# A change to a kernel

A Trainium2 kernel in raw Bass. Each change is traced through the code before it is run; then its result is given, and at the end why.

## The inputs

From the reference program:

~~~python
kernel_name = 'mk_conv_seq_d2_conv_nchw32_r4_f5168c'
~~~

The reference program's inputs, by name, type and shape:

~~~text
x: float32 [16, 32, 32, 32]
L0_conv_w1: float32 [32, 32, 3, 3]
L0_conv_b1: float32 [32]
L0_conv_w2: float32 [32, 64, 3, 3]
L0_conv_b2: float32 [32]
L0_conv_w3: float32 [32, 96, 3, 3]
L0_conv_b3: float32 [32]
L0_conv_w4: float32 [32, 128, 3, 3]
L0_conv_b4: float32 [32]
L0_conv_w5: float32 [32, 160, 3, 3]
L0_conv_b5: float32 [32]
L0_conv_w6: float32 [32, 160, 3, 3]
L0_conv_b6: float32 [32]
L0_conv_H: float32 [32, 32]
L1_conv_w1: float32 [192, 32, 1, 1]
L1_conv_w2: float32 [192, 1, 3, 3]
L1_conv_w3: float32 [32, 192, 1, 1]
~~~

## The kernel

This version passes the check below. Parts that the changes do not touch are left out, as marked.

~~~python
import numpy as np
import concourse.bass as bass
from concourse import mybir
from contextlib import ExitStack
F32 = mybir.dt.float32
F32R = mybir.dt.float32r
F16 = mybir.dt.float16
BF16 = mybir.dt.bfloat16
ALU = mybir.AluOpType
ACT = mybir.ActivationFunctionType
AX = mybir.AxisListType
B, C, S = 16, 32, 32
PX = S * S
NP = 128
PAIRS = B // 2
BATCH = 4
NB = B // BATCH
PLANES = 192
NG = PLANES // C
NT = NG * NB
QMAX = 7.0
SMALL = 1e-8
MAGIC = 12582912.0
IN_BF16 = MAGIC + 0x4340
ZERO = 192.0
HALF = 512
GRANT = 4
MADE = 12
# ... lines 29 to 37 left out
CUT = 386
SLOT = 3 * CUT
assert SLOT >= BATCH * FIELD
W1 = NG * NP
W3 = 2 * W1
WX = W3 + NG * 16
W2 = WX + NG * 9
# ... lines 45 to 47 left out
def fields_phase(keep, batch, m, q):
    pi, pl = q // 2, q % 2
    two = keep.fields[32 * q:32 * q + 32, batch, FIELD * m:FIELD * (m + 2)]
# ... lines 51 to 53 left out
def dense_block(nc, block, semaphore, x_res, x_pads, x_mix, w_conv, bias, w_mix, h_cols, h_rows, b6, w_int, ident_in, keep):
    with ExitStack() as ctx:
        def sb(name, shape, dt=F32):
            return ctx.enter_context(nc.sbuf_tensor(name, shape, dt))
# ... lines 58 to 69 left out
        w2_sum = sb("w2_sum", [NP, NG])
# ... lines 71 to 83 left out
        sums_ps = ctx.enter_context(nc.psum_tensor("sums_ps", [NP, 4, HALF], F32))
# ... lines 85 to 106 left out
        s3_done, st_done, sum_done = sem("s3_done"), sem("st_done"), sem("sum_done")
# ... lines 108 to 112 left out
        def steps(eng, step):
# ... lines 114 to 116 left out
            with eng.Fori(0, 2) as k:
# ... lines 118 to 123 left out
        def conv_sums(s, u):
            return (mix_ps if is_first(s) else sums_ps)[:, 2 * u:2 * u + 2]
        def own_sum(s, u, f):
            return conv_sums(s, u)[64:NP, (f - 1) // 2, :]
        def side_sums(s, u, f):
            if f == 4:
                return conv_sums(s, u)[:, 0, :]
            return sums_ps[:, 2 * u + 1, :] if is_first(s) else mix_ps[:, u, :]
        def banks(p, u):
            return sums_ps if not u and is_before_last(p) else mix_ps
# ... lines 134 to 143 left out
        def mixed(p, u):
            at = 0 if is_before_last(p) else PX // 4 * u
            return banks(p, u)[0:96, :, at:at + PX // 4] if is_before_last(p) else mix_ps[0:96, :, at:at + PX // 4]
# ... lines 147 to 149 left out
        def _(sp):
# ... lines 151 to 178 left out
            sp.dma_start(bias_sb[:], bias).then_inc(c_in, 16)
# ... lines 180 to 186 left out
            def step(s, odd, batch):
# ... lines 188 to 214 left out
                sp.wait_ge(mx_done, p + GRANT)
# ... lines 216 to 218 left out
        def _(pool):
            nc.gpsimd.memset(keep.magic[:], IN_BF16).then_inc(keep.made, 1)
            nc.gpsimd.memset(keep.fields[:], 0.0).then_inc(fields_zeroed, 1)
            nc.gpsimd.memset(keep.minus_zero[:], -ZERO).then_inc(keep.made, 1)
            nc.gpsimd.memset(keep.zero_pt[:], ZERO).then_inc(keep.made, 1)
            nc.gpsimd.memset(keep.c2_most[:], 0.0).then_inc(keep.made, 1)
            pool.wait_ge(w_quantised, 1)
            w_q = keep.w_q
            for g in range(NG):
                pool.wait_ge(own_ready[1], (2 + g // 3) * 3 + 1)
                values = w_q[:, W3:WX].rearrange("p (g t) -> p g t", t=16)[:, g, :]
                nc.gpsimd.tensor_tensor(
                    out=keep.diag[:, g], in0=keep.blocks[:].unsqueeze(1).broadcast_to([NP, 16, C]),
                    in1=values.unsqueeze(2).broadcast_to([NP, 16, C]), op=ALU.mult).then_inc(keep.made, 1)
            w3 = w_q[:, W1:W3].rearrange("p (g m) -> p g m", m=NP)
            pool.wait_ge(own_ready[1], 4 * 3 + 1)
            for half in (0, 64):
                nc.gpsimd.tensor_copy(keep.w3_swap[:, :, half:half + 64], w3[:, :, 64 - half:NP - half])\
                    .then_inc(keep.made, 1)
        @block.scalar
        def _(act):
            def relu(s, f, u):
# ... lines 241 to 249 left out
                nc.scalar.activation(r[u][:], by_rows(conv_sums(s, u)[0:64, (f - 1) // 2, :]),
                                     ACT.Relu, bias=bias_sb[0:64, f - 1:f]).then_inc(relu_done[u], 1)
            def take_part(s, f, u):
# ... lines 253 to 261 left out
                nc.scalar.activation(part[u][:], by_rows(own_sum(s, u, f)),
                                     ACT.Identity, bias=bias_sb[64:NP, f - 1:f]).then_inc(part_out[u], 1)
            def high_2(s, u):
                act.wait_ge(added[u], s * 2 + 1)
                nc.scalar.activation(own(2, u, 0), part[u][:], ACT.Relu).then_inc(high2_done[u], 1)
# ... lines 267 to 271 left out
            def high_f(s, u):
# ... lines 273 to 277 left out
                nc.scalar.activation(F_hl[u][:, 0], F[u][:], ACT.Relu).then_inc(f_hi[u], 1)
            def high_4(s, u):
# ... lines 280 to 282 left out
                for h in range(2):
                    k = slice(32 * h, 32 * h + 32)
                    last = nc.scalar.activation(X4[u][k, h], part[u][k].rearrange("p a b l -> p (a b l)"), ACT.Relu)
                last.then_inc(x4_hi[u], 1)
            def copy_4(u):
                for h in range(2):
                    k = slice(32 * h, 32 * h + 32)
                    last = nc.scalar.activation(X4[u][64:96, h], part[u][k].rearrange("p a b l -> p (a b l)"),
                                                ACT.Relu)
                last.then_inc(x4_copied[u], 1)
            def take_mix(p, u, groups=range(8)):
                n = p * 2 + u
                act.wait_ge(s1_done, p + GRANT)
# ... lines 296 to 361 left out
            act.wait_ge(sum_done, 2 * PAIRS - 2)
            for q in range(4):
                nc.scalar.activation(fields_phase(keep, NB - 1, 0, q), values_phase(keep, NB - 1, 0, q), ACT.Copy)
            act.wait_ge(sum_done, 2 * PAIRS)
            for q in range(4):
                last = nc.scalar.activation(fields_phase(keep, NB - 1, 2, q), values_phase(keep, NB - 1, 2, q),
                                            ACT.Copy)
            last.then_inc(keep.last_fields, 1)
        @block.vector
        def _(dve):
            for free in (zt_done, st_done, mx_done):
                dve.sem_inc(free, GRANT)
# ... lines 374 to 381 left out
            def split_2(s, u):
                dve.wait_ge(high2_done[u], s + 1)
                for b in range(2):
                    last = nc.vector.scalar_tensor_tensor(
                        out=own(2, u, 1)[:, :, b, :], in0=part[u][:, :, b, :], scalar=0.0,
                        in1=own(2, u, 0)[:, :, b, :].bitcast(F32), op0=ALU.max, op1=ALU.subtract)
                last.then_inc(own_ready[u], 1)
# ... lines 389 to 410 left out
            def low_4(s, u):
                dve.wait_ge(x4_hi[u], s + 1)
                for h in range(2):
                    k, low = slice(32 * h, 32 * h + 32), slice(32 - 32 * h, 64 - 32 * h)
                    last = nc.vector.scalar_tensor_tensor(
                        out=X4[u][low, h], in0=part[u][k].rearrange("p a b l -> p (a b l)"), scalar=0.0,
                        in1=X4[u][k, h].bitcast(F32), op0=ALU.max, op1=ALU.subtract)
                last.then_inc(x4_lo[u], 1)
            def turn_s1(p, u):
                n = p * 2 + u
                dve.wait_ge(s1_done, p + (1 + GRANT + (u if is_before_last(p) else 0)))
                dve.wait_ge(s3_done, n + (GRANT - 1))
# ... lines 423 to 425 left out
            def turn_back(p, u):
                dve.wait_ge(s3_done, p * 2 + u + (1 + GRANT))
                nc.vector.transpose(
                    St[:, u].rearrange("p (l i) -> p l i", i=C),
                    banks(p, u)[:, 2 + u, 0:PX // 4].rearrange("p (o l) -> p l o", o=C)).then_inc(st_done, 1)
            def add_up(p, u, odd, batch):
                m, pair = 2 * (1 - odd) + u, 1 - odd
                if u == 0:
                    dve.wait_ge(c_in, 32)
                    dve.wait_ge(xb_in[pair], (batch + 1) * 16)
                dve.wait_ge(st_done, p * 2 + u + (1 + GRANT))
                st = St[:, u].rearrange("p (l pi i) -> p pi l i", l=PH // 2, pi=2)
                xt = xb[pair][:, u].rearrange("p (l pi i) -> p pi l i", l=PH // 2, pi=2)
                for pi in range(2):
                    for a in range(2):
                        k = slice(64 * a, 64 * a + 64)
                        last = nc.vector.scalar_tensor_tensor(
                            out=keep.values[64 * pi:64 * pi + 64, batch, m, PH // 2 * a:PH // 2 * (a + 1), :],
                            in0=st[k, pi], scalar=b6_sb[k], in1=xt[k, pi], op0=ALU.add, op1=ALU.add)
                last.then_inc(sum_done, 1)
            def largest(p, odd, batch):
                dve.wait_ge(sum_done, p * 2 + 2)
                m = 2 * (1 - odd)
                nc.vector.tensor_reduce(keep.mx[:, bass.ts(p, 1)], keep.values[:, batch, m:m + 2],
                                        AX.XYZ, ALU.max, apply_absolute_value=True).then_inc(mx_done, 1)
            def largest_last(u):
                dve.wait_ge(sum_done, 2 * PAIRS - 1 + u)
                nc.vector.tensor_reduce(keep.mx[:, PAIRS - 1 + u:PAIRS + u], keep.values[:, NB - 1, 2 + u],
                                        AX.XY, ALU.max, apply_absolute_value=True).then_inc(mx_done, 1)
# ... lines 455 to 459 left out
            def link(ins):
                done[0] += 1
                ins.then_inc(chain, 1)
                dve.wait_ge(chain, done[0])
            def weight_peaks():
                w = w_raw[:].rearrange("p n m -> p (n m)")
                dve.wait_ge(int_in, 16)
                nc.vector.tensor_reduce(stat[:, 0:1], w[:, 0:W1], AX.X, ALU.max, apply_absolute_value=True)
                nc.vector.tensor_reduce(stat[:, 1:2], w[:, WX:W2], AX.X, ALU.max, apply_absolute_value=True)
                nc.vector.tensor_reduce(stat[:, 2:3], w[:, W1:W3], AX.X, ALU.max, apply_absolute_value=True)\
                    .then_inc(stat_ready, 1)
            def top_weights():
                dve.wait_ge(stat_turned, 1)
                dve.wait_ge(id_in, 16)
                link(nc.vector.tensor_reduce(top[:], sums_ps[0:3, 1, 0:NP], AX.X, ALU.max))
                nc.vector.tensor_scalar(top_d[:], ident[0:3, 0:3], top[:], None, ALU.mult).then_inc(top_ready, 1)
            def weight_scales():
                dve.wait_ge(spread, 1)
                link(nc.vector.tensor_scalar(keep.w_scale[:], sums_ps[:, 3, HALF - 3:HALF], 1.0 / QMAX, SMALL,
# ... lines 479 to 481 left out
            def quantise_weights():
                w = w_raw[:].rearrange("p n m -> p (n m)")
                for n, (a, b) in enumerate(((0, W1), (W3, W2), (W1, W3))):
                    last = nc.vector.tensor_scalar(w[:, a:b], w[:, a:b], inv[:, n:n + 1], MAGIC,
                                                   ALU.mult, ALU.add)
                link(last)
                link(nc.vector.tensor_scalar(keep.w_q[:], w[:, 0:W2], MAGIC, None, ALU.subtract))
            def sum_weights():
                w_q = keep.w_q
                link(nc.vector.tensor_reduce(w2_sum[:], w_q[:, WX:W2].rearrange("p (g t) -> p g t", t=9),
                                             AX.X, ALU.add))
                nc.vector.tensor_scalar(keep.w2_bias[:], w2_sum[:], -ZERO, None, ALU.mult)
                with nc.allow_low_precision("sums of at most 42, exact in bfloat16"):
                    nc.vector.tensor_reduce(keep.w3_sum[:], w_q[:, W1:W3].rearrange("p (g m) -> p m g", m=NP),
                                            AX.X, ALU.add)
                for q in range(4):
                    last = nc.vector.tensor_copy(keep.blocks[32 * q:32 * q + 32],
                                                 ident[32 * q:32 * q + 32, 32 * q:32 * q + 32])
                last.then_inc(w_quantised, 1)
# ... lines 501 to 508 left out
            def low_w(n):
                dve.wait_ge(w_hi, n + 1)
                cols = slice(64 if n in ALONE else 0, NP)
# ... lines 512 to 530 left out
            def step(s, odd, batch):
                p = s - 1
                before = 1 - odd, batch - odd
                if is_last(s):
# ... lines 535 to 537 left out
                    add_up(p - 1, 0, *before)
                    turn_s1(p, 0)
                    add_up(p - 1, 1, *before)
                    turn_back(p, 0)
                    add_up(p, 0, odd, batch)
                    largest(p - 1, *before)
# ... lines 544 to 575 left out
                if has_finish(s):
                    add_up(p - 1, 0, *before)
# ... lines 578 to 588 left out
                if has_finish(s):
                    add_up(p - 1, 1, *before)
                    largest(p - 1, *before)
                    into_fields(*before)
# ... lines 593 to 610 left out
        def _(pe):
            pe.sem_inc(s3_done, GRANT)
            pe.sem_inc(s1_done, GRANT)
            def conv(s, u, f, n, bank, start):
                for d in range(3):
                    for h, (wp, xp) in enumerate(((0, 0), (0, 1), (1, 0))):
                        last = nc.tensor.matmul(conv_sums(s, u)[:, bank, :], w_hl[:, wp, n, d, :],
                                                D[f][u][:, xp, :, 4 * d:4 * d + RUN],
                                                start=start and d == 0 and h == 0,
                                                stop=d == 2 and h == 2, skip_group_check=True)
                return last
# ... lines 622 to 624 left out
            def turn_peaks():
# ... lines 626 to 628 left out
                nc.tensor.transpose(sums_ps[0:3, 1, 0:NP], stat[:], ident[:]).then_inc(stat_turned, 1)
            def spread_weights():
                pe.wait_ge(top_ready, 1)
                pe.wait_ge(added[1], 1)
                nc.tensor.matmul(sums_ps[:, 3, HALF - 3:HALF], ones[0:3, :], top_d[:], start=True, stop=True)\
# ... lines 634 to 643 left out
            def conv0_first(u):
                for n, (w, x) in enumerate(((0, 0), (1, 0), (0, 1))):
# ... lines 646 to 652 left out
                    for d in range(3):
                        last = nc.tensor.matmul(conv_sums(0, u)[:, 0, :], w_hl[:, w, 0, d, :],
                                                D[0][u][:, x, :, 4 * d:4 * d + RUN], start=n == 0 and d == 0,
                                                stop=n == 2 and d == 2, skip_group_check=True)
                last.then_inc(conv0_done[u], 1)
# ... lines 658 to 660 left out
            def conv_alone(s, u, f, n):
                weights(s, n + 1)
                for d in range(3):
                    for w, x in ((0, 1), (1, 0)):
                        last = nc.tensor.matmul(side_sums(s, u, f), w_hl[:, w, n, d, :],
                                                D[f - 1][u][:, x, :, 4 * d:4 * d + RUN],
                                                start=d == 0 and w == 0, stop=d == 2 and w == 1, skip_group_check=True)
                last.then_inc(conv_done[u], 1)
# ... lines 669 to 683 left out
            def mix_ready(p, u):
                pe.wait_ge(f_lo[u], p + 1)
                if banks(p, u) is not sums_ps:
                    for done in (zt_done, st_done) if u else (zt_done,):
                        pe.wait_ge(done, p * 2 + GRANT)
# ... lines 689 to 691 left out
            def mix_rows(p, u, g):
                h, k = g // 4, slice(NP * (g % 4), NP * (g % 4) + NP)
                if g >= 4:
                    pe.wait_ge(y_out, (p * 2 + u) * 8 + (g - 3))
                elif banks(p, u) is sums_ps and g % 2 == 0:
                    pe.wait_ge(added[g // 2], 2 * PAIRS)
                y = banks(p, u)[:, g % 4, 0:MIX]
                for n, (wp, xp) in enumerate(((0, 0), (0, 1), (1, 0))):
                    nc.tensor.matmul(y, F_hl[u][:, xp, h, k], mix_hl[:, wp],
                                     start=n == 0, stop=False, skip_group_check=True)
            def mix_x4(p, u, g):
                nc.tensor.matmul(banks(p, u)[:, g % 4, 0:MIX], X4[u][:, g // 4, NP * (g % 4):NP * (g % 4) + NP],
                                 mix4_hl[:], start=False, stop=True, skip_group_check=True).then_inc(y_done, 1)
            def mix(p, u, rows_first=0):
                mix_ready(p, u)
                for g in range(rows_first):
                    mix_rows(p, u, g)
                mix_x4_ready(p, u)
                for g in range(rows_first):
                    mix_x4(p, u, g)
                for g in range(rows_first, 8):
                    mix_rows(p, u, g)
                    mix_x4(p, u, g)
            def stage1(p, *us):
                pe.wait_ge(y_out, p * 16 + 8 * (us[-1] + 1))
                pe.sem_inc(s1_begun, 1)
                out = banks(p, us[0])
                for d in range(3):
                    for j in range(4):
                        k = slice(32 * j, 32 * j + 32)
                        for dy in range(3):
                            at = 96 * d + 32 * dy
                            y = Y[k, us[0]:us[-1] + 1, :, at:at + 32].rearrange("k u g o -> k (u g) o")
                            last = nc.tensor.matmul(out[32 * dy:32 * dy + 32, j, 0:PX // 4 * len(us)], hc[k, d], y,
                                                    start=d == 0, stop=d == 2, skip_group_check=True)
                last.then_inc(s1_done, 1)
            def stage3(p, u):
                pe.wait_ge(zt_done, p * 2 + (u + 1 + GRANT))
                zt = Zt[:, u, :].rearrange("p (o q l) -> p q o l", q=4, o=C)
                for q in range(4):
# ... lines 732 to 737 stand in the diff
                if is_last(s):
                    mix_ready(p, 0)
                    for g in range(4):
                        mix_rows(p, 0, g)
                    mix_x4_ready(p, 0)
                    for g in range(4):
                        mix_x4(p, 0, g)
                    for g in range(4, 8):
                        mix_rows(p, 0, g)
                        mix_x4(p, 0, g)
                    pe.wait_ge(zt_done, p * 2 + GRANT)
                    for u in range(2):
                        stage3(p - 1, u)
                    stage1(p, 0)
                    mix_ready(p, 1)
                    mix_x4_ready(p, 1)
                    for g in range(4):
                        mix_rows(p, 1, g)
                        mix_x4(p, 1, g)
                    stage3(p, 0)
                    for g in range(4, 8):
# ... lines 759 to 765 stand in the diff
                    conv0_first(1)
                    conv0_on(0, 0)
                    conv1_alone(0, 0)
                    conv0_on(0, 1)
                    conv1_alone(0, 1)
                else:
                    if is_second(s):
                        conv0_on(1, 0)
                        pe.wait_ge(scales_ready, 1)
                        conv0_on(1, 1)
                        transform_ready()
                        for u in range(2):
                            pe.wait_ge(added[u], 2)
                    else:
                        conv0(s, 0)
                        conv0_on(s, 0)
                        conv0(s, 1)
                        conv0_on(s, 1)
                    mix(p, 0, 4 if is_second(s) else 0)
                    conv1_alone(s, 0)
                    conv1_alone(s, 1)
                conv1(s, 0)
                conv1(s, 1)
                if has_finish(s):
                    pe.wait_ge(y_out, p * 16 + 8)
                    stage3(p - 1, 0)
                    stage3(p - 1, 1)
# ... lines 793 to 796 left out
                    conv0(1, 0)
                    conv0(1, 1)
                    spread_weights()
                if dct:
                    mix(p, 1)
                conv3(s, 0)
                conv3(s, 1)
                if dct:
                    stage1(p, 0, 1)
            pe.wait_ge(ones_set, 1)
            for _ in range(8):
                nc.tensor.matmul(mix_ps[:, 3, 0:NP], ones[:], ones[:], start=True, stop=True)
            steps(pe, step)
def quantised_block(nc, block, semaphore, out, keep):
    w_q, fields, ident, ones = keep.w_q, keep.fields, keep.ident, keep.ones
    minus_zero, zero_pt, c2_most, w3_swap, diag = (
        keep.minus_zero, keep.zero_pt, keep.c2_most, keep.w3_swap, keep.diag)
    with ExitStack() as ctx:
        def sb(name, shape, dt=F32):
            return ctx.enter_context(nc.sbuf_tensor("q_" + name, shape, dt))
        def sem(name):
            return semaphore("q_" + name)
        stat = sb("stat", [NP, 3])
        top = sb("top", [1, 3])
        sc = sb("sc", [NP, 3, 5])
        last_scale = sb("last_scale", [NP, 1])
        w1_bias = sb("w1_bias", [NP, NG])
# ... lines 824 to 833 stand in the diff
        ps = ctx.enter_context(nc.psum_tensor("ps", [NP, 8, HALF], F32))
        turned_ps, spread_ps = ps[:, 6], ps[:, 7]
        chain = sem("chain")
        stat_ready, turned, top_ready, spread = sem("stat_ready"), sem("turned"), sem("top_ready"), sem("spread")
        scale_ready = sem("scale_ready")
        xq_ready, xq_act = sem("xq_ready"), sem("xq_act")
        w1_summed, w1_bias_ready = sem("w1_summed"), sem("w1_bias_ready")
        c1_folded, c2_folded, c2_peaks = sem("c1_folded"), sem("c2_folded"), sem("c2_peaks")
        c2_half = sem("c2_half")
        c1_done, c1_out, c1_out_dve = sem("c1_done"), sem("c1_out"), sem("c1_out_dve")
        q2_ready = sem("q2_ready")
        c2_done, c2_out = sem("c2_done"), sem("c2_out")
        q3_ready, q3_act = sem("q3_ready"), sem("q3_act")
        scale_read = sem("scale_read")
        c3_done, c3_out = sem("c3_done"), sem("c3_out")
        stored = [[sem(f"stored{n}{h}") for h in range(2)] for n in range(2)]
        @block.sync
        def _(sp):
            for b in range(NB):
                for h in range(2):
                    sp.wait_ge(c3_out, 2 * b + h + 1)
                    at = slice(HALF * h, HALF * h + HALF)
                    sp.dma_start(out[b, :, at], res[:, b % 2, at]).then_inc(stored[b % 2][h], 16)
            for n in range(2):
                for h in range(2):
# ... lines 859 to 865 stand in the diff
            act.wait_ge(scale_ready, 1)
# ... lines 867 to 880 stand in the diff
                    act.wait_ge(c2_done, g * NB + (b + 1))
                    nc.scalar.activation(I[:, g, b, 0:PX], ps[:, 2 * b:2 * b + 2].rearrange("p k n -> p (k n)"),
                                         ACT.Relu, bias=keep.w2_bias[:, bass.ts(g, 1)]).then_inc(c2_out, 1)
            act.wait_ge(scale_ready, 3)
            for b in range(NB):
                mine = slice(5 if b == 0 else 4, NG)
                nc.scalar.activation(Iq[:, mine, b, 0:PX], I[:, mine, b, 0:PX], ACT.Identity, bias=zero_pt[:],
# ... lines 888 to 895 stand in the diff
                done[0] += 1
                ins.then_inc(chain, 1)
                dve.wait_ge(chain, done[0])
            def rescale(n, between=None):
                v = sc[:, n]
                if n:
                    link(nc.vector.tensor_tensor(out=v[:, 0:1], in0=sc[:, n - 1, 2:3],
                                                 in1=keep.w_scale[:, n - 1:n], op=ALU.mult))
                dve.wait_ge(turned, n + 1)
                nc.vector.tensor_reduce(top[0:1, n:n + 1], turned_ps[0:1, 0:NP], AX.X, ALU.max)\
                    .then_inc(top_ready, 1)
                if between:
                    between()
                dve.wait_ge(spread, n + 1)
                if n:
                    link(nc.vector.tensor_tensor(out=v[:, 1:2], in0=spread_ps[:, 0:1], in1=v[:, 0:1],
                                                 op=ALU.mult))
                    link(nc.vector.tensor_scalar(v[:, 2:3], v[:, 1:2], 1.0 / QMAX, SMALL, ALU.mult, ALU.max))
                    link(nc.vector.reciprocal(v[:, 4:5], v[:, 2:3]))
                    nc.vector.tensor_tensor(out=v[:, 3:4], in0=v[:, 0:1], in1=v[:, 4:5],
                                            op=ALU.mult).then_inc(scale_ready, 1)
                else:
                    link(nc.vector.tensor_scalar(v[:, 2:3], spread_ps[:, 0:1], 1.0 / QMAX, SMALL,
                                                 ALU.mult, ALU.max))
                    nc.vector.reciprocal(v[:, 3:4], v[:, 2:3]).then_inc(scale_ready, 1)
                dve.wait_ge(scale_ready, n + 1)
            def keep_w1_bias():
                dve.wait_ge(w1_summed, 1)
                nc.vector.tensor_copy(w1_bias[:], ps[:, 5, 0:NG]).then_inc(w1_bias_ready, 1)
# ... lines 925 to 956 stand in the diff
                for b in range(NB):
                    nc.vector.tensor_scalar(q2[:, par, b], I[:, g, b, :], sc[:, 1, 3:4], ZERO,
                                            ALU.mult, ALU.add).then_inc(q2_ready, 1)
            def peaks(g):
                for b in range(NB):
                    dve.wait_ge(c2_out, g * NB + (b + 1 + GRANT))
                    dve.wait_ge(c2_folded, g * NB + (b - 1 + GRANT))
                    most = c2_most[:, b % 2]
                    nc.vector.tensor_tensor(out=most, in0=most, in1=I[:, g, b, 0:PX],
                                            op=ALU.max).then_inc(c2_folded, 1)
            def fold_peaks():
                dve.wait_ge(c2_folded, (NG - 1) * NB + GRANT)
                link(nc.vector.tensor_tensor(out=c2_most[:, 0], in0=c2_most[:, 0], in1=c2_most[:, 1], op=ALU.max))
                half = PX // 2
                link(nc.vector.tensor_tensor(out=c2_most[:, 1, 0:half], in0=c2_most[:, 0, 0:half],
                                             in1=c2_most[:, 0, half:PX], op=ALU.max))
                nc.vector.tensor_reduce(c2_peak[:, NB:NB + 1], c2_most[:, 1, 0:half], AX.X, ALU.max)
            def last_peaks(g):
                for b in range(NB):
                    dve.wait_ge(c2_out, g * NB + (b + 1 + GRANT))
                    nc.vector.tensor_scalar(I[:, g, b, 0:PX], I[:, g, b, 0:PX], 0.0, 0.0, ALU.max, ALU.max,
                                            accum_out=c2_peak[:, b:b + 1]).then_inc(c2_peaks, 1)
            quantise(0, 0)
            quantise(1, 1)
            with dve.Fori(0, NG // 2 - 1) as k:
                for par in range(2):
                    peaks(k * 2 + par)
                    quantise(k * 2 + (par + 2), par)
            peaks(NG - 2)
            fold_peaks()
            last_peaks(NG - 1)
            dve.wait_ge(c2_peaks, NB)
            nc.vector.tensor_reduce(stat[:, 2:3], c2_peak[:], AX.X, ALU.max).then_inc(stat_ready, 1)
            rescale(2)
            nc.vector.tensor_tensor(out=last_scale[:], in0=sc[:, 2, 2:3], in1=keep.w_scale[:, 2:3],
                                    op=ALU.mult).then_inc(scale_read, 1)
            dve.wait_ge(scale_read, 1)
            def add_result(b):
                for h in range(2):
# ... lines 996 to 998 left out
                    at = slice(HALF * h, HALF * h + HALF)
                    nc.vector.scalar_tensor_tensor(
                        out=res[:, b % 2, at], in0=ps[:, 2 * b + h], scalar=last_scale[:],
                        in1=keep.values[:, b].rearrange("p m l i -> p (m l i)")[:, at],
                        op0=ALU.mult, op1=ALU.add).then_inc(c3_out, 1)
            for b in range(NB):
                mine = slice(0, 5 if b == 0 else 4)
                nc.vector.tensor_scalar(Iq[:, mine, b, 0:PX], I[:, mine, b, 0:PX], sc[:, 2, 3:4], ZERO,
                                        ALU.mult, ALU.add).then_inc(q3_ready, 1)
                if b:
                    add_result(b - 1)
            add_result(NB - 1)
        @block.tensor
        def _(pe):
            def spread_stat(n, between=None):
                pe.wait_ge(stat_ready, n + 1)
                nc.tensor.transpose(turned_ps[0:1, 0:NP], stat[:, n:n + 1], ident[:]).then_inc(turned, 1)
                if between:
                    between()
                pe.wait_ge(top_ready, n + 1)
                nc.tensor.matmul(spread_ps[:, 0:1], ones[0:1, :], top[0:1, n:n + 1],
                                 start=True, stop=True).then_inc(spread, 1)
            def keep_busy(count, bank=5):
                for _ in range(count):
                    nc.tensor.matmul(ps[:, bank], w_q[:, 0:NP], w_q[:, 0:HALF], start=True, stop=True)
            def sum_w1():
                for g in range(NG):
                    last = nc.tensor.matmul(ps[:, 5, g:g + 1], w_q[:, NP * g:NP * g + NP], minus_zero[:, 0:1],
                                            start=True, stop=True)
                last.then_inc(w1_summed, 1)
# ... lines 1029 to 1057 stand in the diff
            spread_stat(1, between=lambda: keep_busy(2))
            for links in range(LINKS + 5, LINKS + 8):
                pe.wait_ge(chain, links)
# ... lines 1061 to 1067 stand in the diff
                if g:
                    pe.wait_ge(c2_out, (g - 1) * NB + two + 2 + GRANT)
                for n, quarter in enumerate(zip(*(c2_tile(row, col) for row in range(2) for col in range(2)))):
                    if n in C2_TURNS:
                        pe.wait_ge(c2_half, sets * 8 + C2_TURNS[n])
                    for row, col, b, h, pi, u, v, first, final in quarter:
                        rows = slice(64 * row, 64 * row + 64)
                        field = q2[rows, par, two + b, 2 * h * FIELD:2 * (h + 1) * FIELD]\
                            .rearrange("p (m l i) -> p m l i", m=2, i=FS)
                        at = 4 * (2 * u + v) + 2 * pi
                        last = nc.tensor.matmul(
                            ps[64 * col:64 * col + 64, 2 * (two + b) + h],
                            diag[rows, g, at:at + 2].rearrange("p q c -> p (q c)"),
                            field[:, :, u:u + PH, v:v + PH], start=first and row == b,
                            stop=final and row != b, skip_group_check=True)
                        if final and row == b:
                            last.then_inc(c2_half, 1)
                last.then_inc(c2_done, 2)
            for g in range(NG):
                for two in range(0, NB, 2):
                    c2_pair(g, two)
            def zero_points(*banks):
                for bank in banks:
                    nc.tensor.matmul(ps[:, bank], keep.w3_sum[:], minus_zero[:], start=True, stop=False,
                                     skip_group_check=True)
            for b in range(NB - 1):
                pe.wait_ge(c2_out, NT - NB + b + 1 + GRANT)
                keep_busy(2, 2 * b)
                pe.wait_ge(c2_peaks, b + 1)
                keep_busy(2, 2 * b)
                if b < 2:
                    zero_points(2 * b, 2 * b + 1)
            pe.wait_ge(c2_out, NT + GRANT)
            spread_stat(2, between=lambda: zero_points(4, 5))
            for links in range(LINKS + 9, LINKS + 12):
                pe.wait_ge(chain, links)
                keep_busy(1, 6)
            pe.wait_ge(scale_read, 1)
            keep_busy(4, 6)
            zero_points(6, 7)
            for b in range(NB):
                pe.wait_ge(q3_ready, b + 1)
                pe.wait_ge(q3_act, b + 1)
                for h in range(2):
                    bank = ps[:, 2 * b + h]
                    for g in range(NG):
                        w3 = w3_swap[:, g] if b % 2 else w_q[:, W1 + NP * g:W1 + NP * g + NP]
                        last = nc.tensor.matmul(bank, w3,
                                                Iq[:, g, b, HALF * h:HALF * h + HALF], start=False,
                                                stop=g == NG - 1, skip_group_check=True)
                    last.then_inc(c3_done, 1)
def c2_tile(row, col):
    for b, h in ((0, 0), (0, 1), (1, 0), (1, 1)) if row == 0 else ((1, 0), (1, 1), (0, 0), (0, 1)):
        pi = col ^ b
        taps = [(u, v) for u in range(2) for v in ((row,) if row == pi else (0, 1))]
# ... lines 1123 to 1140 stand in the diff
    keep = Kept()
    with ExitStack() as ctx:
        def sb(name, shape, dt=F32):
            return ctx.enter_context(nc.sbuf_tensor(name, shape, dt))
        keep.fields = sb("fields", [NP, NB, SLOT])
        keep.values = sb("values", [NP, NB, BATCH, PH, PH])
        keep.mx = sb("mx", [NP, PAIRS + 1])
        keep.ident, keep.ones = sb("ident", [NP, NP]), sb("ones", [NP, NP])
        keep.magic = sb("magic", [NP, 1])
        keep.blocks = sb("blocks", [NP, C], BF16)
        keep.minus_zero, keep.zero_pt = sb("minus_zero", [NP, HALF], BF16), sb("zero_pt", [NP, 1])
        keep.c2_most = sb("c2_most", [NP, 2, PX], F16)
        keep.w3_swap = sb("w3_swap", [NP, NG, NP], BF16)
        keep.diag = sb("diag", [NP, NG, 16, C], BF16)
        keep.w2_bias = sb("w2_bias", [NP, NG])
        keep.w3_sum = sb("w3_sum", [NP, NP], BF16)
        keep.w_scale = sb("w_scale", [NP, 3])
        keep.w_q = sb("w_q", [NP, W2], BF16)
        def semaphore(name):
            return ctx.enter_context(nc.semaphore(name))
        keep.made, keep.last_fields, keep.mx_done = semaphore("made"), semaphore("last_fields"), semaphore("mx_done")
        block = ctx.enter_context(nc.Block())
        dense_block(nc, block, semaphore, x_res, x_pads, x_mix, w_conv, bias, w_mix, h_cols, h_rows, b6, w_int, ident, keep)
        quantised_block(nc, block, semaphore, out, keep)
def lay_out(a):
    f = {n: np.asarray(v) for n, v in a.items()}
    groups = ((0, (1, 2)), (0, (3, 4)), (1, (0, 2)), (1, (3, 4)), (2, (3, 4)), (3, (0, 4)))
    w_conv = np.zeros((4, C, len(groups), 3, 2, 2, C), np.float32)
    for n, (feature, convs) in enumerate(groups):
        for h, conv in enumerate(convs):
            if conv:
                w = f[f"L0_conv_w{conv}"][:, C * feature:C * feature + C]
                for q, u in enumerate((0, 1, -1, 2)):
# ... lines 1174 to 1177 left out
    for q, u in enumerate((0, 2, -2, 4)):
# ... lines 1179 to 1182 left out
    bias = np.stack([np.tile(f[f"L0_conv_b{n}"], 4) for n in range(1, 5)], 1)
# ... lines 1184 to 1199 left out
    w1 = np.zeros((BATCH, C, NG, BATCH, C), np.float32)
    w3 = np.zeros((BATCH, C, NG, BATCH, C), np.float32)
    for m in range(BATCH):
        w1[m, :, :, m, :] = f["L1_conv_w1"].reshape(NG, C, C).transpose(2, 0, 1)
        w3[m, :, :, m, :] = f["L1_conv_w3"].reshape(C, NG, C).transpose(2, 1, 0)
    w2 = np.tile(f["L1_conv_w2"].reshape(NG, C, 9).transpose(1, 0, 2).reshape(C, NG * 9), (4, 1))
    w_x = np.zeros((2, 2, C, NG, 2, 2, 2, 2), np.float32)
    taps = f["L1_conv_w2"].reshape(NG, C, 3, 3)
# ... lines 1208 to 1214 left out
    return {
        "x_res": x_res.reshape(PAIRS, NP, 2 * PX // 4), "x_pads": x_pads.reshape(B, NP, DSZ), "w_conv": w_conv.reshape(NP, 6, 3 * NP), "bias": bias,
# ... lines 1217 to 1233 left out
~~~

## The check

Each version is built for the chip and then run in the instruction-level simulator with its race detector on. The run must end, and the outputs must be finite and agree with the reference within bounds. A version can fail by a data race, a semaphore race, a deadlock, NaN or inf, wrong values, a read of memory that it has not written, or a refusal by the build. The simulator fills memory that was never written with NaN and refuses most reads of bytes that still belong to an earlier tile.

## Change 1, to the kernel above

~~~diff
--- before.py
+++ after.py
@@ -732,6 +732,10 @@
                     last = nc.tensor.matmul(banks(p, u)[32 * q:32 * q + 32, 2 + u, 0:PX // 4], hr[:], zt[:, q],
                                             start=True, stop=True, skip_group_check=True)
                 last.then_inc(s3_done, 1)
+            def idle(count):
+                for _ in range(count):
+                    nc.tensor.matmul(sums_ps[:, 0], keep.w_q[:, 0:NP], keep.minus_zero[:], start=True, stop=True,
+                                     skip_group_check=True)
             def step(s, odd, batch):
                 p = s - 1
                 dct = not is_first(s)
@@ -759,7 +763,15 @@
                         mix_rows(p, 1, g)
                         mix_x4(p, 1, g)
                     stage1(p, 1)
+                    pe.wait_ge(keep.made, MADE)
+                    pe.wait_ge(st_done, p * 2 + (1 + GRANT))
+                    idle(5)
                     stage3(p, 1)
+                    idle(2)
+                    pe.wait_ge(st_done, p * 2 + (2 + GRANT))
+                    idle(5)
+                    pe.wait_ge(sum_done, p * 2 + 2)
+                    idle(1)
                     return
                 if is_first(s):
                     conv0_first(0)
@@ -824,10 +836,12 @@
         xq = sb("xq", [NP, NB, SLOT])
         x_low = xq[:].bitcast(BF16).rearrange("p b (n k) -> p (b n) k", k=2)[:, :, 0]
         I = sb("I", [NP, NG, NB, SLOT], F16)
-        by_two = I[:].rearrange("p g b (k n) -> p g (b k) n", n=CUT)
+        by_tile = I[:].rearrange("p g b (k n) -> p (g b k n)", n=CUT).rearrange("p (t n) -> p t n", n=2 * CUT)
+        x_cuts = xq[:].rearrange("p b (k n) -> p (b k) n", n=CUT)
+        f_cuts = fields[:].rearrange("p b (k n) -> p (b k) n", n=CUT)
         Iq = I[:].bitcast(BF16)
-        c1_peak = sb("c1_peak", [NP, NG // 2 * len(C1_DVE) + 1])
-        c1_most = sb("c1_most", [NP, 2, 2, CUT], F16)
+        c1_peak = sb("c1_peak", [NP, len(C1_DVE) + 1])
+        c1_most = sb("c1_most", [NP, 2, 2 * CUT], F16)
         c2_peak = sb("c2_peak", [NP, NB + 1])
         q2 = sb("q2", [NP, 2, NB, SLOT], BF16)
         res = sb("res", [NP, 2, BATCH * PH * PH])
@@ -859,7 +873,6 @@
                     sp.wait_ge(stored[n][h], 16 * NB // 2)
         @block.scalar
         def _(act):
-            act.sem_inc(c1_out, GRANT)
             act.sem_inc(c2_out, GRANT)
             act.wait_ge(keep.made, MADE)
             act.wait_ge(keep.last_fields, 1)
@@ -867,14 +880,13 @@
             nc.scalar.activation(xq[:, NB - 1, :], fields[:, NB - 1], ACT.Identity,
                                  bias=keep.magic[:], scale=sc[:, 0, 3:4]).then_inc(xq_act, 1)
             act.wait_ge(w1_bias_ready, 1)
-            with act.Fori(0, NG // 2) as k:
-                for j in C1_ACT:
-                    act.wait_ge(c1_done, k * C1_TILES + (j + 1))
-                    if j in C1_OFFSET:
-                        nc.scalar.activation(c1_tile(by_two, k, j), c1_slot(ps, j), ACT.Relu).then_inc(c1_out, 1)
-                    else:
-                        nc.scalar.activation(c1_tile(by_two, k, j), c1_slot(ps, j), ACT.Relu,
-                                             bias=w1_bias[:, bass.ts(k * 2 + c1_group(j), 1)]).then_inc(c1_out, 1)
+            for n in C1_ACT:
+                act.wait_ge(c1_done, n + 1)
+                if n in C1_OFFSET:
+                    nc.scalar.activation(c1_tile(by_tile, n), c1_slot(ps, n), ACT.Relu).then_inc(c1_out, 1)
+                else:
+                    nc.scalar.activation(c1_tile(by_tile, n), c1_slot(ps, n), ACT.Relu,
+                                         bias=w1_bias[:, n // 6:n // 6 + 1]).then_inc(c1_out, 1)
             act.wait_ge(scale_ready, 2)
             with act.Fori(0, NG) as g:
                 for b in range(NB):
@@ -888,8 +900,6 @@
                                      scale=sc[:, 2, 3:4]).then_inc(q3_act, 1)
         @block.vector
         def _(dve):
-            dve.sem_inc(c1_out_dve, GRANT)
-            dve.sem_inc(c1_folded, GRANT)
             dve.sem_inc(c2_folded, GRANT)
             done = [0]
             def link(ins):
@@ -925,32 +935,36 @@
             dve.wait_ge(keep.made, MADE)
             dve.wait_ge(keep.mx_done, GRANT + PAIRS + 1)
             nc.vector.tensor_reduce(stat[:, 0:1], keep.mx[:], AX.X, ALU.max).then_inc(stat_ready, 1)
-            link(nc.vector.memset(c1_most[:], 0.0))
             rescale(0, between=keep_w1_bias)
-            for b in range(NB - 1):
-                nc.vector.tensor_scalar(xq[:, b, :], fields[:, b], sc[:, 0, 3:4], IN_BF16,
+            for cuts in (slice(0, 2), slice(2, 6), slice(6, 9)):
+                nc.vector.tensor_scalar(x_cuts[:, cuts], f_cuts[:, cuts], sc[:, 0, 3:4], IN_BF16,
                                         ALU.mult, ALU.add).then_inc(xq_ready, 1)
-            with dve.Fori(0, NG // 2) as k:
-                since = 0
-                for n, j in enumerate(C1_DVE):
-                    dve.wait_ge(c1_done, k * C1_TILES + (j + 1))
-                    nc.vector.tensor_scalar(c1_tile(by_two, k, j), c1_slot(ps, j), 0.0, 0.0, ALU.max, ALU.max,
-                                            accum_out=c1_peak[:, bass.ts(k * len(C1_DVE) + n, 1)])\
-                        .then_inc(c1_out_dve, 1)
-                    until = C1_ACT.index(j + 1) if n < len(C1_DVE) - 1 else len(C1_ACT)
-                    for i in range(since, until):
-                        dve.wait_ge(c1_out, k * len(C1_ACT) + (i + 1 + GRANT))
-                        dve.wait_ge(c1_folded, k * len(C1_ACT) + (max(i - 1, 0) + GRANT))
-                        most = c1_most[:, i % 2]
-                        nc.vector.tensor_tensor(out=most, in0=most, in1=c1_tile(by_two, k, C1_ACT[i]),
-                                                op=ALU.max).then_inc(c1_folded, 1)
-                    since = until
-            dve.wait_ge(c1_out_dve, NG // 2 * len(C1_DVE) + GRANT)
-            dve.wait_ge(c1_folded, NG // 2 * len(C1_ACT) + GRANT)
+            def fold_pair(i):
+                dve.wait_ge(c1_out, 2 * i + 2)
+                if i == 1:
+                    nc.vector.tensor_tensor(out=c1_most[:], in0=c1_pair(by_tile, 0), in1=c1_pair(by_tile, 1),
+                                            op=ALU.max).then_inc(c1_folded, 1)
+                else:
+                    dve.wait_ge(c1_folded, i - 1)
+                    nc.vector.tensor_tensor(out=c1_most[:], in0=c1_most[:], in1=c1_pair(by_tile, i),
+                                            op=ALU.max).then_inc(c1_folded, 1)
+            since = 1
+            for m, n in enumerate(C1_DVE):
+                until = sum(pair[1] < n for pair in C1_PAIRS)
+                for i in range(since, until):
+                    fold_pair(i)
+                since = max(since, until)
+                dve.wait_ge(c1_done, n + 1)
+                nc.vector.tensor_scalar(c1_tile(by_tile, n), c1_slot(ps, n), 0.0, 0.0, ALU.max, ALU.max,
+                                        accum_out=c1_peak[:, m:m + 1]).then_inc(c1_out_dve, 1)
+            for i in range(since, len(C1_PAIRS)):
+                fold_pair(i)
+            dve.wait_ge(c1_out_dve, len(C1_DVE))
+            dve.wait_ge(c1_folded, len(C1_PAIRS) - 1)
             link(nc.vector.tensor_tensor(out=c1_most[:, 0], in0=c1_most[:, 0], in1=c1_most[:, 1], op=ALU.max))
-            link(nc.vector.tensor_tensor(out=c1_most[:, 1, 0], in0=c1_most[:, 0, 0], in1=c1_most[:, 0, 1],
-                                         op=ALU.max))
-            link(nc.vector.tensor_reduce(c1_peak[:, NG // 2 * len(C1_DVE):], c1_most[:, 1, 0], AX.X, ALU.max))
+            link(nc.vector.tensor_tensor(out=c1_most[:, 1, 0:CUT], in0=c1_most[:, 0, 0:CUT],
+                                         in1=c1_most[:, 0, CUT:2 * CUT], op=ALU.max))
+            link(nc.vector.tensor_reduce(c1_peak[:, len(C1_DVE):], c1_most[:, 1, 0:CUT], AX.X, ALU.max))
             nc.vector.tensor_reduce(stat[:, 1:2], c1_peak[:], AX.X, ALU.max).then_inc(stat_ready, 1)
             rescale(1)
             def quantise(g, par):
@@ -1029,29 +1043,32 @@
             pe.wait_ge(keep.made, MADE)
             spread_stat(0, between=sum_w1)
             pe.wait_ge(w1_bias_ready, 1)
-            with pe.Fori(0, NG // 2) as k:
-                for j in range(C1_TILES):
-                    last_in = (j - 4) % C1_TILES
-                    mine, out_by = (C1_DVE, c1_out_dve) if last_in in C1_DVE else (C1_ACT, c1_out)
-                    before = mine.index(last_in) - (0 if j >= 4 else len(mine))
-                    pe.wait_ge(out_by, k * len(mine) + (before + 1 + GRANT))
-                    par, first = divmod(2 * j, NB * 3)
-                    pe.wait_ge(xq_ready, min((first + 1) // 3 + 1, NB - 1) if par == 0 else NB - 1)
-                    if par or (first + 1) // 3 == NB - 1:
-                        pe.wait_ge(xq_act, 1)
-                    for h in range(2):
-                        if j in C1_OFFSET:
-                            nc.tensor.matmul(c1_slot(ps, j)[:, h], w_q[:, bass.ts(k * 2 + par, NP)],
-                                             minus_zero[:, 0:CUT], start=True, stop=False)
-                        at = CUT * (first + h)
-                        last = nc.tensor.matmul(c1_slot(ps, j)[:, h], w_q[:, bass.ts(k * 2 + par, NP)],
-                                                x_low[:, at:at + CUT],
-                                                start=j not in C1_OFFSET, stop=True)
-                    last.then_inc(c1_done, 1)
-            pe.wait_ge(c1_out_dve, NG // 2 * len(C1_DVE) + GRANT)
-            for left in range(3, -1, -1):
-                pe.wait_ge(c1_folded, NG // 2 * len(C1_ACT) - left + GRANT)
-                keep_busy(2)
+            def offset(n):
+                for h in range(2):
+                    nc.tensor.matmul(c1_slot(ps, n)[:, h], w_q[:, NP * (n // 6):NP * (n // 6) + NP],
+                                     minus_zero[:, 0:CUT], start=True, stop=False, skip_group_check=True)
+            for n in C1_AHEAD:
+                offset(n)
+            for n in range(C1_TILES):
+                if n >= 4:
+                    mine, out_by = (C1_DVE, c1_out_dve) if n - 4 in C1_DVE else (C1_ACT, c1_out)
+                    pe.wait_ge(out_by, mine.index(n - 4) + 1)
+                if n < 6:
+                    pe.wait_ge(xq_ready, (1, 2, 2, 3, 3, 3)[n])
+                if n == 4:
+                    pe.wait_ge(xq_act, 1)
+                if n in C1_OFFSET and n not in C1_AHEAD:
+                    offset(n)
+                for h in range(2):
+                    at = CUT * (2 * (n % 6) + h)
+                    last = nc.tensor.matmul(c1_slot(ps, n)[:, h], w_q[:, NP * (n // 6):NP * (n // 6) + NP],
+                                            x_low[:, at:at + CUT], start=n not in C1_OFFSET, stop=True,
+                                            skip_group_check=True)
+                last.then_inc(c1_done, 1)
+            for left in range(1, -1, -1):
+                pe.wait_ge(c1_folded, len(C1_PAIRS) - 1 - left)
+                keep_busy(4 - left, 1 if left else 5)
+            pe.wait_ge(c1_out_dve, len(C1_DVE))
             for links in range(LINKS + 1, LINKS + 4):
                 pe.wait_ge(chain, links)
                 keep_busy(1)
@@ -1061,7 +1078,6 @@
                 keep_busy(1)
             pe.wait_ge(scale_ready, 2)
             keep_busy(2)
-            pe.wait_ge(c1_out_dve, NG // 2 * len(C1_DVE) + GRANT)
             def c2_pair(g, two):
                 par, sets = g % 2, (g * NB + two) // 2
                 pe.wait_ge(q2_ready, g * NB + two + 2)
@@ -1123,18 +1139,20 @@
         for n, (u, v) in enumerate(taps):
             yield row, col, b, h, pi, u, v, n == 0, n == len(taps) - 1
 C2_TURNS = {4: 2, 8: 6, 10: 8}
-LINKS = 2
-C1_OFFSET = [0, 2, 3, 6, 7, 10, 11]
-C1_TILES = 12
-C1_DVE = [2, 6, 10]
-C1_ACT = [j for j in range(C1_TILES) if j not in C1_DVE]
-def c1_slot(ps, j):
-    return ps[:, 2 * (j % 4):2 * (j % 4) + 2, 0:CUT]
-def c1_group(j):
-    return divmod(2 * j, NB * 3)[0]
-def c1_tile(by_two, k, j):
-    par, first = divmod(2 * j, NB * 3)
-    return by_two[:, k * 2 + par, first:first + 2, :]
+LINKS = 1
+C1_TILES = 6 * NG
+C1_DVE = [4, 8, 13, 17, 22, 26, 31, 35]
+C1_ACT = [n for n in range(C1_TILES) if n not in C1_DVE]
+C1_PAIRS = list(zip(C1_ACT[0::2], C1_ACT[1::2]))
+C1_OFFSET = C1_DVE + [0, 1, 2, 6, 7, 11, 12, 16, 20, 24, 25, 29, 33]
+C1_AHEAD = [0, 1, 2]
+def c1_slot(ps, n):
+    return ps[:, 2 * (n % 4):2 * (n % 4) + 2, 0:CUT]
+def c1_tile(by_tile, n):
+    return by_tile[:, n].rearrange("p (k i) -> p k i", k=2)
+def c1_pair(by_tile, i):
+    a, b = C1_PAIRS[i]
+    return by_tile[:, a:b + 1:b - a]
 class Kept:
     pass
 def program(nc, x_res, x_pads, x_mix, w_conv, bias, w_mix, h_cols, h_rows, b6, w_int, ident, out):
~~~

### Trace

1. Hunks in order.
 - PE gains `idle(count)`, which writes all of `sums_ps[:, 0]` from `keep.w_q` and `keep.minus_zero`.
 - The last dense step gains 13 such matmuls and waits on `keep.made`, `st_done` and `sum_done`.
 - `by_two` becomes `by_tile`; `x_cuts` and `f_cuts` are added; `c1_peak` and `c1_most` are reshaped.
 - ACT: the c1 loop is unrolled over its 28 tiles and the `c1_out` grant is removed.
 - DVE: two grants and the `c1_most` memset are removed, the xq slices are recut, and folding goes by pairs.
 - PE: c1 is unrolled, with `offset`, `C1_AHEAD` and new keep-busy banks. The `c1_out_dve` wait in front of `c2_pair` moves earlier.
 - Constants: `LINKS` 2 to 1, plus the tile lists.

2. Operands of `idle`. `w_q[:, 0:NP]` is 128 bf16 columns and `minus_zero` is 512 bf16. The output is 512 fp32, exactly one 2 KiB bank, which the Trainium skill gives as the limit for one matmul. Can the reads come before the writes? `pe.wait_ge(keep.made, MADE)` asks for 12. Pool adds 4 (magic, minus_zero, zero_pt, c2_most), 6 diag and 2 swap: 12. Pool started on `w_q` only after `w_quantised`, so both operands are complete. Pool's highest own wait is `own_ready[1]` 13, a value from a step long before the last.

3. Who else touches `sums_ps` bank 0 in the last step? `banks(p, 0)` is `sums_ps`, so the mix output, stage1 output and stage3 output of u = 0 live there. The mix output is read before `y_out`, and `stage1(p, 0)` waits for that. The stage1 output is read by `turn_s1(p, 0)` (part of it is left out), and `stage3(p, 0)` waits `zt_done` for `p * 2 + 1 + GRANT`. `turn_back(p, 0)` reads bank 2, and the first `idle` also follows `st_done >= p*2 + 1 + GRANT`. With u = 1 everything is in `mix_ps`, so `idle(2)` beside `turn_back(p, 1)` uses another bank.

4. Can the new waits deadlock? `st_done` starts at GRANT and gains one per `turn_back`, so the target for (p,0) is GRANT+2p+1. `turn_back(p, 0)` needs `s3_done` from `stage3(p, 0)`, issued earlier; `stage1(p, 1)` is also issued before the wait. The printed DVE order up to `turn_back(p, 0)` asks nothing later from PE. The second wait, GRANT+2p+2, follows `stage3(p, 1)`. `sum_done` has no grant, and `p * 2 + 2` is the value `largest` uses; with p=7 it is 16, which ACT's `2 * PAIRS` also waits for. The DVE lines for u = 1 are left out, but ACT's final wait shows that 16 is reached.

5. Layout. A group of `I` holds 4·1158 = 4632 elements = 6·772, and six groups make 36 tiles, as `C1_TILES` says. Tile n therefore lies in group n//6, cuts 2(n%6) and the next. The PE offset `CUT * (2 * (n % 6) + h)` into `x_low` (4632 columns) matches, as do the weights `NP * (n // 6)` and the ACT bias `n // 6`.

6. xq readiness. DVE writes cuts 0–1, 2–5 and 6–8; ACT writes 9–11. Tile 0 waits 1; tiles 1 and 2 (cuts 2–5) wait 2; tile 3 (6–7) waits 3; tile 4 (8–9) waits 3 and `xq_act`; tile 5 follows it. Later tiles reread data already covered.

7. Bank reuse at the start. `offset(0..2)` fills banks 0–5; bank 5 held the w1 sums. `w1_bias_ready` comes from the copy out of that bank and is waited first. Tile 3 writes banks 6 and 7, where `spread_ps` was read; its `xq_ready` 3 lies behind `scale_ready`, so those reads have ended. For dense-phase readers, `stat_ready` for n=0 follows every `mx_done`.

8. Accumulation. Offset tiles run `start=True, stop=False`, then the main matmul with `start=False`. Tiles 0–2 occupy separate banks, nothing writes them in between, and each start clears only its own bank. Every `C1_DVE` tile is in `C1_OFFSET`, so DVE needs no bias; ACT tiles outside it receive `w1_bias`. Thus each tile gets the −192 correction once.

9. Folding. `C1_ACT` has 28 entries, giving 14 pairs: (0,1), (2,3), (5,6), (7,9), (10,11), (12,14), (15,16), (18,19), (20,21), (23,24), (25,27), (28,29), (30,32), (33,34). Differences are 1 or 2, so `a:b + 1:b - a` picks exactly two tiles.
 - DVE tile 4: `until` = 2, so fold 1 waits `c1_out` 4 and initialises `c1_most` by writing all of it; no memset is needed.
 - Tile 8: fold 2 waits `c1_out` 6 and `c1_folded` 1.
 - Tile 22: folds 7 and 8; the latter waits 18, meaning tile 21, whose PE slot waits on tile 17, already taken by DVE.
 - Tile 35: folds 12 and 13 wait 26 and 28; tile 34 waits only on ACT's tile 30.

 Every fold needs only ACT tiles below the DVE tile about to run, and these depend on DVE tiles already done. No cycle forms. There are 13 folds in all, equal to `len(C1_PAIRS) - 1`.

10. PE slot waits. n=4 waits `c1_out` 1; n=8 waits `c1_out_dve` 1; n=35 waits for tile 31, the seventh DVE tile. All are exact without grants, and the grants left in the same edit.

11. Tail on PE. `c1_folded` 12 follows fold 12, which saw `c1_out` 26; tile 32 is ACT index 25, so bank 1 is free for `keep_busy(3, 1)`. At 13, `c1_out` is 28, which frees bank 5 (tile 34) and banks 2–3 (tile 33). ScalarE is strict FIFO by the Trainium skill, so the counts name the tiles. Tile 35 in banks 6–7 is covered by `c1_out_dve` 8 before `spread_stat(1)`, so the wait removed in front of `c2_pair` is replaced.

12. Chain counts. rescale(0) makes 1; the c1 reduction makes 2–4; rescale(1) makes 5, then 6–8; fold_peaks 9–10; rescale(2) 11, then 12–14. PE waits 2–4, 6–8 and 10–12 with `LINKS` = 1. The last three were 11–13 of the old numbering, shifted by one.

13. `c1_peak` has 9 columns: 8 accumulator outputs and one reduction, all ordered by `c1_out_dve` 8 and a link. `c1_most[:, 0]` is 772 wide and is halved at CUT correctly. `quantise(0, 0)` reads `I` after `c1_out` 28 and all DVE tiles.

14. Weighing. No fault was found on the printed lines. The riskiest new access is `idle` writing `sums_ps[:, 0]`, closed by the `zt_done` wait in `stage3(p, 0)` together with the `st_done` wait. What remains is the left-out last-step code on DVE and ACT. The forecast is a pass.

Verdict before the run: it passes the check (chance of passing: 88 in 100).

### Result

The version passed the check. It also gave the right result on a Trainium2 chip.

## Why change 1 passed

A near version failed with a data race:

~~~text
PsumBankConflict: PSUM bank conflict (core 0): PE WRITE(ps) and the earlier Activation READ(ps) both use PSUM bank 5, partitions 0-31, and nothing orders them: the earlier instruction is Activation instruction #357 and engine PE is only synchronized with Activation instructions through #355.
Prior Instruction I-3787 : ACT Activation wait:S[q_c1_done]>=35 out=[dt.float16@q_I_set+26248:[[27792, 128], [1, 772]]] in=[dt.float32@ps_set+2048:[[4096, 128], [512, 2], [1, 386]], dt.float32@q_w1_bias_set+5:[[6, 128], [1, 1]], 1, 0] func=ActivationFunctionType.Relu  update:S[q_c1_out]++1
[cut]
~~~

From that version to this one:

~~~diff
--- before.py
+++ after.py
@@ -1068,5 +1068,5 @@
             for left in range(1, -1, -1):
                 pe.wait_ge(c1_folded, len(C1_PAIRS) - 1 - left)
-                keep_busy(4 - left)
+                keep_busy(4 - left, 1 if left else 5)
             pe.wait_ge(c1_out_dve, len(C1_DVE))
             for links in range(LINKS + 1, LINKS + 4):
~~~

The place where the near version broke is the PE tail after the last c1 tile. There PE writes whole banks with `keep_busy` while ACT may still be reading the last tiles.

With `left` = 1, PE waits for `c1_folded` 12. That increment comes from fold 12, whose `dve.wait_ge(c1_out, 2 * i + 2)` is 26. `c1_out` 26 covers ACT indices 0 to 25, ending at tile 32. By `c1_slot`, tile 32 holds banks 0 and 1, tile 33 banks 2 and 3, and tile 34 banks 4 and 5. Tile 34 is index 27 and needs `c1_out` 28, which only fold 13 waits for. `keep_busy(4 - left, 1 if left else 5)` therefore writes bank 1 after 12 and bank 5 only after 13.

The near version wrote `keep_busy(4 - left)`, so bank 5 came at 12. Its message names the read: `wait:S[q_c1_done]>=35` and `I` offset 26248 = 34 × 772 are tile 34, and source offset 2048 starts at bank 4. PE was synchronized through #355, likely tile 32; the read was #357.

The rule comes from the message, and the Trainium skill's PSUM page agrees: two engines in one bank and quadrant must be ordered.

The trace in hindsight. The forecast was right. Step 11 decided it: it takes `c1_folded` 12 to `c1_out` 26 and tile 32, gives bank 1 to `keep_busy(3, 1)`, and leaves bank 5 until 13, when `c1_out` is 28. The near version's message confirms that arithmetic. Recounted: 28 ACT tiles, 14 pairs, 13 folds, and chain waits 2–4, 6–8 and 10–12 with `LINKS` = 1. Step 14 names a different access as the riskiest; the near version's run points to the one in step 11. Steps 3 and 4 leaned on left-out lines; the passing run settles their order for the simulator. The separate chip run gave the right result.

To carry over. When filler matmuls wait on a fold count, follow the count back to the last tile whose read it proves done, and check by the slot formula that the bank written is not that of a later tile still being read.
